# A change to a kernel

A Trainium2 kernel in Tile for eight cores. Each change is traced through the code before it is run; then its result is given, and at the end why.

## The inputs

From the reference program:

~~~python
kernel_name = 'mk_recurrent_d1_jaxref_r4_cca3bb'
~~~

The reference program's inputs, by name, type and shape, before any split over the cores:

~~~text
L0_attn_x: bfloat16 [4, 512, 512]
L0_attn_W_Q: bfloat16 [16, 512, 128]
L0_attn_W_K: bfloat16 [16, 512, 128]
L0_attn_W_V: bfloat16 [16, 512, 128]
L0_attn_W_O: bfloat16 [16, 128, 512]
L0_attn_b_Q: bfloat16 [16, 128]
L0_attn_b_K: bfloat16 [16, 128]
L0_attn_b_V: bfloat16 [16, 128]
L0_attn_b_O: bfloat16 [512]
L0_ffn_gate_w: bfloat16 [1408, 512]
L0_ffn_up_w: bfloat16 [1408, 512]
L0_ffn_down_w: bfloat16 [512, 1408]
L0_ffn_gate_s: bfloat16 [1408]
L0_ffn_up_s: bfloat16 [1408]
L0_ffn_down_s: bfloat16 [512]
~~~

## The kernel

This version passes the check below.

~~~python
import math
import concourse.bass as bass
import concourse.libnrt as libnrt
from concourse import mybir
from concourse.masks import make_identity
from concourse.replica_groups import get_dma_mask_from_physical
AF = mybir.ActivationFunctionType
ALU = mybir.AluOpType
AX = mybir.AxisListType
ET = mybir.EngineType
BF = mybir.dt.bfloat16
F32 = mybir.dt.float32
ALL = ("core_a", "core_b", "hbm")
NH = 8
NI = 176
NC_I = 11
SC = 1.0 / math.sqrt(128.0)
LO, HI = 1e-25, 1e20
def input_shard_spec():
    return {
        "L0_attn_x": (("core_a", "core_b"), None, None),
        "L0_attn_W_Q": ("hbm", None, None),
        "L0_attn_W_K": ("hbm", None, None),
        "L0_attn_W_V": ("hbm", None, None),
        "L0_attn_W_O": ("hbm", None, None),
        "L0_attn_b_Q": ("hbm", None),
        "L0_attn_b_K": ("hbm", None),
        "L0_attn_b_V": ("hbm", None),
        "L0_ffn_gate_w": (ALL, None),
        "L0_ffn_up_w": (ALL, None),
        "L0_ffn_down_w": (ALL, None),
        "L0_ffn_gate_s": (ALL,),
        "L0_ffn_up_s": (ALL,),
        "L0_ffn_down_s": (ALL,),
    }
def _target(arm, r):
    node = arm.pa.node_id
    lg = arm.logical - arm.logical % 8 + r
    pa = libnrt.PhysicalAddress.from_phys(libnrt.logical_to_physical_core_id(lg, node), node)
    return pa, get_dma_mask_from_physical(arm.pa.phys, pa.phys)
def _nbits(m):
    return bin(m).count("1")
def kernel(tc, ins, outs):
    nc = tc.nc
    I = {k[3:]: v for k, v in ins.items()}
    out = outs[0]
    x = I["attn_x"]
    with tc.sbuf_pool(name="const", bufs=1) as cp, tc.sbuf_pool(name="work", bufs=3) as wp, \
            tc.psum_pool(name="ps", bufs=2) as pp:
        x_sb = cp.tile([128, 4, 512], BF, name="x_sb")
        xm = cp.tile([128, 2, 512], BF, name="xm")
        vec = cp.tile([16, 128], BF, name="vec")
        gw = cp.tile([88, 2, 512], BF, name="gw")
        uw = cp.tile([88, 2, 512], BF, name="uw")
        raw = cp.tile([128, 2, 4, 176], BF, name="raw")
        gub = cp.tile([128, 2, 176], BF, name="gub")
        dw = cp.tile([64, 1408], BF, name="dw")
        fsc = cp.tile([64, 1], BF, name="fsc")
        fsf = cp.tile([64, 1], F32, name="fsf")
        WQ = cp.tile([128, NH, 512], BF, name="WQ")
        WK = cp.tile([128, NH, 512], BF, name="WK")
        WV = cp.tile([128, NH, 512], BF, name="WV")
        WO = cp.tile([128, NH, 512], BF, name="WO")
        bO = cp.tile([128, 512], BF, name="bO")
        mine = cp.tile([128, 2112], BF, name="mine")
        every = cp.tile([128, 8, 2112], BF, name="every")
        xn = cp.tile([128, 4, 512], BF, name="xn")
        xnT = cp.tile([128, 4, 512], BF, name="xnT")
        xnTm = cp.tile([128, 4, 256], BF, name="xnTm")
        bVb = cp.tile([128, NH, 128], BF, name="bVb")
        acc = cp.tile([128, 4, 512], F32, name="acc")
        sp = cp.tile([128, 4, 512], BF, name="sp")
        srecv = cp.tile([128, 2, 512], BF, name="srecv")
        stot = cp.tile([128, 2, 512], BF, name="stot")
        gr = cp.tile([128, 8, 2, 512], BF, name="gr")
        for t, eng in ((0, nc.sync), (3, nc.scalar), (1, nc.sync), (2, nc.sync)):
            eng.dma_start(out=x_sb[:, t, :], in_=x[0, 128 * t:128 * t + 128, :])
        for w, wname in ((gw, "ffn_gate_w"), (uw, "ffn_up_w")):
            nc.sync.dma_start(out=w[:], in_=I[wname].rearrange("(a p) d -> p a d", a=2))
        def wload(dst, name, lo, hi):
            nc.sync.dma_start(out=dst[:, lo:hi, :],
                              in_=I[name][lo:hi].rearrange("h (p c) e -> p h (c e)", p=128))
        for lo, hi in ((0, 1), (1, 2), (2, 4), (4, 6), (6, 8)):
            wload(WQ, "attn_W_Q", lo, hi)
            wload(WK, "attn_W_K", lo, hi)
            wload(WV, "attn_W_V", lo, hi)
            if lo == 0:
                for k, bname in enumerate(("attn_b_Q", "attn_b_K")):
                    nc.sync.dma_start(out=vec[8 * k:8 * k + 8, :], in_=I[bname][:, :])
                nc.sync.dma_start(out=bVb[:], in_=I["attn_b_V"].rearrange("(o h) e -> o h e", o=1).broadcast_to([128, NH, 128]))
                for k, sname in enumerate(("ffn_gate_s", "ffn_up_s")):
                    nc.sync.dma_start(out=gub[:, k, :],
                                      in_=I[sname].rearrange("(o i) -> o i", o=1).broadcast_to([128, 176]))
            if lo == 1:
                nc.sync.dma_start(out=dw[:], in_=I["ffn_down_w"][:, :])
            nc.sync.dma_start(out=WO[:, lo:hi, :], in_=I["attn_W_O"][lo:hi].rearrange("h e d -> e h d"))
        nc.sync.dma_start(out=bO[:], in_=I["attn_b_O"].rearrange("(o d) -> o d", o=1).broadcast_to([128, 512]))
        warm = cp.tile([128, 128], BF, name="warm")
        nc.vector.memset(warm[:], 0.0)
        tiny = cp.tile([128, 1], F32, name="tiny")
        nc.vector.memset(tiny[:], 1.0)
        mhalf = cp.tile([128, 1], F32, name="mhalf")
        nc.vector.memset(mhalf[:], -0.5)
        ident = cp.tile([128, 128], BF, name="ident")
        mv = cp.tile([128, 4, 2], F32, name="mv")
        rstd = cp.tile([128, 4], F32, name="rstd")
        ve = cp.tile([128, 4], F32, name="ve")
        nmean = cp.tile([128, 1], F32, name="nmean")
        bcol = cp.tile([128, 16], F32, name="bcol")
        stt = [cp.tile([128, 6], F32, name=f"st{t}") for t in range(3)]
        scr = cp.tile([128, 512], BF, name="scr")
        etiny = cp.tile([128, 2], F32, name="etiny")
        def warmup(n):
            pwm = pp.tile([128, 128], F32, name="z", bufs=1)
            for _ in range(n):
                nc.tensor.matmul(pwm[:], warm[:], warm[:], start=True, stop=True)
        def bn(t):
            nc.vector.bn_stats(stt[t][:], x_sb[:, t, :])
        def aggr(t):
            nc.vector.bn_aggr(mv[:, t, :], stt[t][:])
        def rsq(t):
            eng = nc.gpsimd if t in (1, 3) else nc.vector
            eng.tensor_scalar(out=ve[:, t:t + 1], in0=mv[:, t, 1:2], scalar1=1e-5, scalar2=None, op0=ALU.add)
            nc.gpsimd.tensor_tensor(out=rstd[:, t:t + 1], in0=ve[:, t:t + 1], in1=mhalf[:], op=ALU.pow)
        def apply(t):
            nc.vector.tensor_scalar(out=xn[:, t, :], in0=x_sb[:, t, :], scalar1=mv[:, t, 0:1],
                                    scalar2=rstd[:, t:t + 1], op0=ALU.subtract, op1=ALU.mult)
        def act_mean(t):
            nc.scalar.activation(scr[:], x_sb[:, t, :], AF.Copy, scale=1.0 / 512, accum_out=mv[:, t, 0:1])
            nc.scalar.mul(nmean[:], mv[:, t, 0:1], -1.0 / math.sqrt(512.0))
        def act_var(t):
            nc.scalar.activation(scr[:], x_sb[:, t, :], AF.Square, bias=nmean[:], scale=1.0 / math.sqrt(512.0),
                                 accum_out=mv[:, t, 1:2])
        pxs = {}
        def xtr(t):
            px = pxs[t] = (pp.tile([128, 4, 128], BF, name="pt") if t in (0, 3) else
                           pp.tile([128, 4, 128], BF, name="z", bufs=1))
            xv = xn[:, t, :].rearrange("p (d c) -> p d c", c=4)
            for c in range(4):
                nc.tensor.transpose(px[:, c, :], xv[:, :, c], ident[:])
        def xev(t, eng):
            (nc.vector.tensor_copy if eng == "v" else nc.scalar.copy)(out=xnT[:, :, 128 * t:128 * t + 128], in_=pxs[t][:])
        p0 = {}
        def proj0(t):
            lo, hi = 128 * t, 128 * t + 128
            for nm, W in (("q", WQ), ("k", WK), ("v", WV)):
                if nm not in p0:
                    p0[nm] = pp.tile([128, 512], F32, name="s", bufs=3)
                for c in range(4):
                    w, xx = W[:, 0, 128 * c:128 * c + 128], xnT[:, c, lo:hi]
                    if nm == "v":
                        w, xx = xx, w
                    nc.tensor.matmul(p0[nm][:, lo:hi], w, xx, start=c == 0, stop=c == 3)
        pgu = [pp.tile([128, 4, 256], BF, name="pj") for _ in range(2)]
        def gu_tr(k, a):
            wv = (gw, uw)[k][:, a, :].rearrange("p (d c) -> p d c", c=4)
            for c in range(4):
                nc.tensor.transpose(pgu[k][:, c, 88 * a:88 * a + 88], wv[:, :, c], ident[0:88, 0:88])
        def gu_ev(k):
            nc.scalar.copy(out=raw[:, k, :, :], in_=pgu[k][:, :, 0:176])
        def gu_scale(k):
            nc.gpsimd.tensor_tensor(out=mine[:, 704 * k:704 * k + 704].rearrange("p (c i) -> p c i", c=4),
                                    in0=raw[:, k, :, :], in1=gub[:, k, :].unsqueeze(1).broadcast_to([128, 4, 176]),
                                    op=ALU.mult)
        with tc.manual_schedule(engines={ET.PE, ET.DVE, ET.Activation, ET.Pool}):
            nc.scalar.activation(etiny[:, 0:1], tiny[:], AF.Exp)
            make_identity(nc, ident[:])
            cap = cp.tile([128, 128], BF, name="cap")
            nc.gpsimd.memset(cap[:], 3e38)
            nc.gpsimd.affine_select(out=cap[:], in_=cap[:], pattern=[[1, 128]], compare_op=ALU.is_ge, fill=0.0,
                                    base=0, channel_multiplier=-1)
            warmup(36)
            act_mean(3)
            bn(0)
            aggr(0)
            rsq(0)
            bn(1)
            aggr(1)
            rsq(1)
            apply(0)
            act_var(3)
            rsq(3)
            gu_tr(0, 0)
            xtr(0)
            bn(2)
            xev(0, "a")
            gu_tr(0, 1)
            gu_tr(1, 0)
            gu_tr(1, 1)
            apply(1)
            aggr(2)
            rsq(2)
            mask = cp.tile([128, 512], BF, name="mask")
            nc.gpsimd.memset(mask[:], 0.0)
            nc.gpsimd.affine_select(out=mask[:, 384:512], in_=mask[:, 384:512], pattern=[[-1, 128]],
                                    compare_op=ALU.is_ge, fill=1e30, base=0, channel_multiplier=1)
            pid_p = nc.gpsimd.partition_id()
            half_p = pid_p % 2
            nc.gpsimd.dma_start(out=fsc[:], in_=I["ffn_down_s"].rearrange("(p a) -> p a", a=1))
            nc.gpsimd.dma_start(out=xm[:], in_=x[0, bass.ds(half_p * 256, 256), :].rearrange("(t p) d -> p t d", p=128))
            xtr(1)
            proj0(0)
            xev(1, "a")
            apply(3)
            xtr(3)
            proj0(1)
            xev(3, "a")
            gu_ev(0)
            gu_ev(1)
            apply(2)
            xtr(2)
            pv = pp.tile([128, 16], BF, name="pt")
            nc.tensor.transpose(pv[:], vec[:], ident[0:16, 0:16])
            xev(2, "v")
            proj0(3)
            nc.vector.tensor_scalar(out=bcol[:, 0:8], in0=pv[:, 0:8], scalar1=SC, scalar2=None, op0=ALU.mult)
            nc.vector.tensor_copy(out=bcol[:, 8:16], in_=pv[:, 8:16])
            proj0(2)
        def ffn_scale():
            gu_scale(0)
            gu_scale(1)
            nc.gpsimd.tensor_copy(out=fsf[:], in_=fsc[:])
            dv = dw[:].rearrange("p (r i) -> p r i", r=8)
            for lo, hi, i0, i1 in ((0, 1024, 0, 128), (1024, 1408, 128, 176)):
                nc.gpsimd.tensor_scalar(out=ds_[:, lo:hi].rearrange("p (r i) -> p r i", r=8), in0=dv[:, :, i0:i1],
                                        scalar1=fsf[:], scalar2=None, op0=ALU.mult)
        def ffn_down():
            pw = pp.tile([128, NC_I, 64], BF, name="pt")
            for c in range(NC_I):
                nc.tensor.transpose(pw[:, c, :], ds_[:, 128 * c:128 * c + 128], ident[0:64, 0:64])
            nc.scalar.copy(out=mine[:, 1408:2112].rearrange("p (c h) -> p c h", c=NC_I), in_=pw[:])
        ds_ = cp.tile([64, 1408], BF, name="ds_")
        ffn_scale()
        with tc.collective(replica_groups=[list(range(8))], shared_outs=[every[:], srecv[:], gr[:]], sems=5) as cc:
            sW, sS, sA, sB, sC = cc.sems
            ev = every
            left = cp.tile([128, 2, 4, 384], BF, name="left")
            ones = cp.tile([128, 1], BF, name="ones")
            nc.gpsimd.memset(ones[:], 1.0)
            ri = cp.tile([128, 4 * NH], F32, name="ri")
            TOFF = (0, 512, 896, 1152)
            st_ = {h: {} for h in range(NH)}
            def proj_q(h):
                pq = pp.tile([128, 512], F32, name="pj")
                for c in range(4):
                    nc.tensor.matmul(pq[:], WQ[:, h, 128 * c:128 * c + 128], xnT[:, c, :], start=c == 0, stop=c == 3)
                return pq
            def evac_q(h, pq):
                QT = wp.tile([128, 512], BF, name="QT")
                nc.scalar.activation(QT[:], pq[:], AF.Identity, bias=bcol[:, h:h + 1], scale=SC)
                st_[h]["QT"] = QT
            def proj_k(h):
                pk = pp.tile([128, 512], F32, name="pj")
                for c in range(4):
                    nc.tensor.matmul(pk[:], WK[:, h, 128 * c:128 * c + 128], xnT[:, c, :], start=c == 0, stop=c == 3)
                evac_k(h, pk)
            def evac_k(h, pk):
                KT = wp.tile([128, 512], BF, name="KT")
                nc.scalar.activation(KT[:], pk[:], AF.Identity, bias=bcol[:, 8 + h:9 + h])
                st_[h]["KT"] = KT
            def proj_v(h):
                pvv = pp.tile([128, 4, 128], F32, name="pj")
                for t in range(4):
                    for c in range(4):
                        nc.tensor.matmul(pvv[:, t, :], xnT[:, c, 128 * t:128 * t + 128],
                                         WV[:, h, 128 * c:128 * c + 128], start=c == 0, stop=c == 3)
                evac_v(h, pvv[:])
            def evac_v(h, pvv):
                V = st_[h]["V"] = wp.tile([128, 4, 128], BF, name="V")
                nc.vector.tensor_tensor(out=V[:], in0=pvv, in1=bVb[:, h, :].unsqueeze(1).broadcast_to([128, 4, 128]), op=ALU.add)
            def scores(h, js):
                d = st_[h]
                if "PT" not in d:
                    d["PT"] = wp.tile([128, 1280], BF, name="PT", bufs=2)
                PT = d["PT"]
                o0, o1 = TOFF[js[0]], TOFF[js[-1]] + 512 - 128 * js[-1]
                ps = pp.tile([128, 512], F32, name="s", bufs=3)
                for j in js:
                    n = 512 - 128 * j
                    o = TOFF[j] - o0
                    nc.tensor.matmul(ps[:, o:o + n], d["KT"][:, 128 * j:128 * j + 128], d["QT"][:, 128 * j:512],
                                     start=True, stop=True)
                nc.scalar.activation(PT[:, o0:o1], ps[:, 0:o1 - o0], AF.Exp)
                for j in js:
                    nc.vector.tensor_tensor(out=PT[:, TOFF[j]:TOFF[j] + 128], in0=PT[:, TOFF[j]:TOFF[j] + 128],
                                            in1=cap[:], op=ALU.min)
            def sums(h):
                PT = st_[h]["PT"]
                sm = st_[h]["sm"] = wp.tile([128, 384], BF, name="sm", bufs=2)
                nc.gpsimd.tensor_tensor(out=sm[:], in0=PT[:, 128:512], in1=PT[:, 512:896], op=ALU.add)
                nc.gpsimd.tensor_tensor(out=sm[:, 128:384], in0=sm[:, 128:384], in1=PT[:, 896:1152], op=ALU.add)
                nc.gpsimd.tensor_tensor(out=sm[:, 256:384], in0=sm[:, 256:384], in1=PT[:, 1152:1280], op=ALU.add)
            def rowsum(h):
                pr = pp.tile([128, 4], F32, name="pt")
                for i in range(4):
                    src = st_[h]["sm"][:, 128 * i - 128:128 * i] if i else st_[h]["PT"][:, 0:128]
                    nc.tensor.matmul(pr[:, i:i + 1], src, ones[:], start=True, stop=True)
                nc.vector.reciprocal(ri[:, 4 * h:4 * h + 4], pr[:])
            def pvmm(h):
                d = st_[h]
                pz = pp.tile([128, 512], F32, name="z", bufs=1)
                for j in range(4):
                    n = 512 - 128 * j
                    nc.tensor.matmul(pz[:, 128 * j:512], d["V"][:, j, :], d["PT"][:, TOFF[j]:TOFF[j] + n],
                                     start=j == 0, stop=j == 3)
                d["zT"] = wp.tile([128, 512], BF, name="zT", bufs=2)
                nc.scalar.copy(out=d["zT"][:], in_=pz[:])
            def w_o(h, ts, r=None):
                for t in ts:
                    pw = pp.tile([128, 512], F32, name="pt")
                    nc.tensor.matmul(pw[:], st_[h]["zT"][:, 128 * t:128 * t + 128], WO[:, h, :], start=True, stop=True)
                    dst = (sp if h == NH - 1 else acc)[:, t, :]
                    sc = 1.0 if r is None else r[:, 4 * h + t:4 * h + t + 1]
                    if h == 0:
                        nc.vector.tensor_scalar(out=dst, in0=pw[:], scalar1=sc, scalar2=None, op0=ALU.mult)
                    else:
                        nc.vector.scalar_tensor_tensor(out=dst, in0=pw[:], scalar=sc, in1=acc[:, t, :], op0=ALU.mult, op1=ALU.add)
            def safe_attention():
                POFF = (0, 128, 384, 768)
                for h in range(NH):
                    evac_q(h, proj_q(h))
                    proj_k(h)
                    proj_v(h)
                    d = st_[h]
                    P = wp.tile([128, 1280], BF, name="P", bufs=2)
                    PT = wp.tile([128, 1280], BF, name="PT", bufs=2)
                    mn, rs, rc = (wp.tile([128, 4], F32, name=nm) for nm in ("mn", "rs", "rc"))
                    for i in range(4):
                        n = 128 * (i + 1)
                        ps = pp.tile([128, 512], F32, name="s", bufs=3)
                        nc.tensor.matmul(ps[:, :n], d["QT"][:, 128 * i:128 * i + 128], d["KT"][:, :n], start=True, stop=True)
                        nc.vector.scalar_tensor_tensor(out=ps[:, :n], in0=ps[:, :n], scalar=-1.0, in1=mask[:, 512 - n:512],
                                                       op0=ALU.mult, op1=ALU.add)
                        nc.vector.tensor_reduce(out=mn[:, i:i + 1], in_=ps[:, :n], op=ALU.min, axis=AX.X)
                        nc.scalar.activation(P[:, POFF[i]:POFF[i] + n], ps[:, :n], AF.Exp, bias=mn[:, i:i + 1], scale=-1.0,
                                             accum_out=rs[:, i:i + 1])
                    nc.vector.reciprocal(rc[:], rs[:])
                    for i in range(4):
                        n = 128 * (i + 1)
                        nc.vector.tensor_scalar(out=P[:, POFF[i]:POFF[i] + n], in0=P[:, POFF[i]:POFF[i] + n],
                                                scalar1=rc[:, i:i + 1], scalar2=None, op0=ALU.mult)
                    for js in ((0, 1), (2, 3)):
                        o0, o1 = TOFF[js[0]], TOFF[js[-1]] + 512 - 128 * js[-1]
                        pa = pp.tile([128, 1024], BF, name="pt")
                        for j in js:
                            for i in range(j, 4):
                                o = TOFF[j] - o0 + 128 * (i - j)
                                nc.tensor.transpose(pa[:, o:o + 128], P[:, POFF[i] + 128 * j:POFF[i] + 128 * j + 128], ident[:])
                        nc.vector.tensor_copy(out=PT[:, o0:o1], in_=pa[:, 0:o1 - o0])
                    d["PT"] = PT
                    pvmm(h)
                    w_o(h, range(4))
            def check_sums():
                ok = cp.tile([128, 2, 4 * NH], F32, name="ok")
                okb = cp.tile([128, 1], BF, name="okb")
                flag = cp.tile([1, 1], mybir.dt.int32, name="flag")
                nc.vector.tensor_scalar(out=ok[:, 0, :], in0=ri[:], scalar1=LO, scalar2=None, op0=ALU.is_ge)
                nc.vector.scalar_tensor_tensor(out=ok[:, 1, :], in0=ri[:], scalar=HI, in1=ok[:, 0, :], op0=ALU.is_le, op1=ALU.mult)
                nc.vector.tensor_reduce(out=okb[:], in_=ok[:, 1, :], op=ALU.min, axis=AX.X)
                pf = pp.tile([1, 1], F32, name="pt")
                nc.tensor.matmul(pf[:], okb[:], ones[:], start=True, stop=True)
                nc.vector.tensor_scalar(out=flag[:], in0=pf[:], scalar1=127.5, scalar2=None, op0=ALU.is_lt)
                return flag
            with tc.manual_schedule(engines={ET.PE, ET.DVE, ET.Activation}):
                evac_q(0, p0["q"])
                evac_k(0, p0["k"])
                evac_v(0, p0["v"][:].rearrange("p (t e) -> p t e", t=4))
                evac_q(1, proj_q(1))
                scores(0, (0,))
                scores(0, (1,))
                proj_k(1)
                scores(0, (2, 3))
                proj_v(1)
            sums(0)
            for h in range(1, NH):
                last = h == NH - 1
                scores(h, (0,))
                scores(h, (1,))
                if h > 1:
                    w_o(h - 2, (2,), ri)
                if not last:
                    evac_q(h + 1, proj_q(h + 1))
                scores(h, (2, 3))
                sums(h)
                if h > 1:
                    w_o(h - 2, (3,), ri)
                pvmm(h - 1)
                if not last:
                    proj_k(h + 1)
                rowsum(h - 1)
                if h == 2:
                    ffn_down()
                    nW = cc.remote_dma_broadcast_einops(every[:], mine[:], remote_sem=sW, repeat="R p f -> S p R f")
                w_o(h - 1, (0,), ri)
                if not last:
                    proj_v(h + 1)
                w_o(h - 1, (1,), ri)
                if h == 5:
                    cc.wait_inc(sW, nW, acquire=[every[:]])
                    nc.gpsimd.tensor_copy(out=xnTm[:], in_=xnT[:, :, bass.ds(half_p * 256, 256)])
                    for k in range(2):
                        for q in range(4):
                            o = 704 * k + 176 * q + 128
                            nc.gpsimd.tensor_copy(out=left[:, k, q, :].rearrange("p (r j) -> p r j", r=8), in_=ev[:, :, o:o + 48])
            hds = {}
            def gate_up(tt, g):
                tk = slice(128 * tt, 128 * tt + 128)
                if g == 0:
                    hds[tt] = wp.tile([128, NC_I, 128], BF, name="hd", bufs=2)
                hd = hds[tt]
                c0 = 4 * g
                cs = range(c0, min(c0 + 4, NC_I))
                w = 128 * len(cs)
                pg = pp.tile([128, 512], F32, name="s", bufs=3)
                if tt == 0:
                    pu = pp.tile([128, 512], F32, name="pj")
                else:
                    pu = pp.tile([128, 512], F32, name="pt")
                for k, pd in enumerate((pg, pu)):
                    for n, c in enumerate(cs):
                        for q in range(4):
                            wt = (ev[:, c, 704 * k + 176 * q:704 * k + 176 * q + 128] if c < 8
                                  else left[:, k, q, 128 * (c - 8):128 * (c - 7)])
                            nc.tensor.matmul(pd[:, 128 * n:128 * n + 128], wt, xnTm[:, q, tk], start=q == 0, stop=q == 3)
                sg = wp.tile([128, 512], BF, name="sg")
                nc.scalar.activation(sg[:, :w], pg[:, :w], AF.Silu)
                nc.vector.tensor_tensor(out=hd[:, c0:c0 + len(cs), :].rearrange("p c t -> p (c t)"), in0=pu[:, :w],
                                        in1=sg[:, :w], op=ALU.mult)
            def down(tt):
                pieces = ((0, 512, sA),) if tt == 0 else ((0, 256, sB), (256, 512, sC))
                for c0, c1, sem in pieces:
                    w = c1 - c0
                    pdn = pp.tile([128, 512], F32, name="pj")
                    for c in range(NC_I):
                        nc.tensor.matmul(pdn[:, :w], hds[tt][:, c, :],
                                         ev[:, c0 // 64:c1 // 64, 1408 + 64 * c:1408 + 64 * c + 64],
                                         start=c == 0, stop=c == NC_I - 1)
                    gg = wp.tile([128, 512], BF, name="gg")
                    nc.scalar.activation(gg[:, :w], pdn[:, :w], AF.Silu)
                    nc.vector.tensor_tensor(out=gg[:, :w], in0=gg[:, :w], in1=stot[:, tt, c0:c1], op=ALU.mult)
                    nc.vector.tensor_tensor(out=gr[:, 0, tt, c0:c1], in0=gg[:, :w], in1=xm[:, tt, c0:c1], op=ALU.add)
                for arm in tc.SwitchCoreId([ET.Pool, ET.SP], n=128):
                    me = arm.logical % 8
                    for c0, c1, sem in pieces:
                        if me:
                            pa, m = _target(arm, 0)
                            cc.remote_dma(gr[:, me, tt, c0:c1], gr[:, 0, tt, c0:c1], remote_sem=sem, pid=pa.pnc,
                                          routing_id=pa.rid, dma_engine_mask=m)
                        else:
                            yo = gr[:, :, tt, c0:c1]
                            tot = 0
                            for r in range(1, 8):
                                pa, _ = _target(arm, r)
                                tot += _nbits(get_dma_mask_from_physical(pa.phys, arm.pa.phys))
                            cc.wait_inc(sem, tot, acquire=[yo])
                            nc.sync.dma_start(
                                out=out.rearrange("b (s t p) d -> t p (b s) d", s=2, t=2)[tt][:, :, c0:c1], in_=yo)
            L = NH - 1
            pvmm(L)
            rowsum(L)
            w_o(L - 1, (2, 3), ri)
            nc.scalar.activation(etiny[:, 1:2], ri[:, 4 * L + 3:4 * L + 4], AF.Silu)
            flag = check_sums()
            w_o(L, (0, 1), ri)
            gate_up(0, 0)
            w_o(L, (2, 3), ri)
            engs = (ET.PE, ET.DVE, ET.Activation)
            bad = nc.values_load(flag[:], engines=engs, min_val=0, max_val=1,
                                 skip_runtime_bounds_check_because="flag is the result of a comparison")
            for arm in tc.Switch({e: bad for e in engs}, 2):
                if arm == 1:
                    safe_attention()
                gate_up(0, 1)
                gate_up(0, 2)
            spb = cp.tile([128, 2, 512], BF, name="spb")
            for arm in tc.SwitchCoreId([ET.Pool], n=128):
                me = arm.logical % 8
                pa, m = _target(arm, me ^ 1)
                oh = 1 - (me & 1)
                cc.remote_dma(srecv[:], sp[:, 2 * oh:2 * oh + 2, :], remote_sem=sS, pid=pa.pnc, routing_id=pa.rid,
                              dma_engine_mask=m)
                cc.wait_inc(sS, _nbits(m), acquire=[srecv[:]])
            for t in range(2):
                own = sp[:, bass.ds(half_p * 2 + t, 1), :].rearrange("p t d -> p (t d)")
                nc.gpsimd.tensor_tensor(out=spb[:, t, :], in0=own, in1=bO[:], op=ALU.add)
            gate_up(1, 0)
            nc.vector.tensor_tensor(out=stot[:], in0=spb[:], in1=srecv[:], op=ALU.add)
            down(0)
            gate_up(1, 1)
            gate_up(1, 2)
            down(1)
~~~

## The check

Each version is built for the chip and then run in the instruction-level simulator with its race detector on. The run must end, and the outputs must be finite and agree with the reference within bounds. A version can fail by a data race, a semaphore race, a deadlock, NaN or inf, wrong values, a read of memory that it has not written, or a refusal by the build. The simulator fills memory that was never written with NaN and refuses most reads of bytes that still belong to an earlier tile. Tile gives a tile its slot at its first write; tiles of one tag take their slots in the order in which the code first writes them, while other ready work may be reordered; a deadlock over slots is found when the kernel is built.

## Change 1, to the kernel above

~~~diff
--- before.py
+++ after.py
@@ -293,6 +293,11 @@
             def rowsum(h):
                 pr = pp.tile([128, 4], F32, name="pt")
                 for i in range(4):
+                    if "sm" not in st_[h]:
+                        for j in range(i + 1):
+                            o = TOFF[j] + 128 * (i - j)
+                            nc.tensor.matmul(pr[:, i:i + 1], st_[h]["PT"][:, o:o + 128], ones[:], start=j == 0, stop=j == i)
+                        continue
                     src = st_[h]["sm"][:, 128 * i - 128:128 * i] if i else st_[h]["PT"][:, 0:128]
                     nc.tensor.matmul(pr[:, i:i + 1], src, ones[:], start=True, stop=True)
                 nc.vector.reciprocal(ri[:, 4 * h:4 * h + 4], pr[:])
@@ -350,13 +355,14 @@
                     d["PT"] = PT
                     pvmm(h)
                     w_o(h, range(4))
-            def check_sums():
-                ok = cp.tile([128, 2, 4 * NH], F32, name="ok")
-                okb = cp.tile([128, 1], BF, name="okb")
-                flag = cp.tile([1, 1], mybir.dt.int32, name="flag")
+            ok = cp.tile([128, 2, 4 * NH], F32, name="ok")
+            okb = cp.tile([128, 1], BF, name="okb")
+            flag = cp.tile([1, 1], mybir.dt.int32, name="flag")
+            def check_a():
                 nc.vector.tensor_scalar(out=ok[:, 0, :], in0=ri[:], scalar1=LO, scalar2=None, op0=ALU.is_ge)
                 nc.vector.scalar_tensor_tensor(out=ok[:, 1, :], in0=ri[:], scalar=HI, in1=ok[:, 0, :], op0=ALU.is_le, op1=ALU.mult)
                 nc.vector.tensor_reduce(out=okb[:], in_=ok[:, 1, :], op=ALU.min, axis=AX.X)
+            def check_b():
                 pf = pp.tile([1, 1], F32, name="pt")
                 nc.tensor.matmul(pf[:], okb[:], ones[:], start=True, stop=True)
                 nc.vector.tensor_scalar(out=flag[:], in0=pf[:], scalar1=127.5, scalar2=None, op0=ALU.is_lt)
@@ -371,29 +377,24 @@
                 proj_k(1)
                 scores(0, (2, 3))
                 proj_v(1)
-            sums(0)
-            for h in range(1, NH):
-                last = h == NH - 1
+            for h in range(1, NH - 1):
                 scores(h, (0,))
                 scores(h, (1,))
                 if h > 1:
                     w_o(h - 2, (2,), ri)
-                if not last:
-                    evac_q(h + 1, proj_q(h + 1))
+                evac_q(h + 1, proj_q(h + 1))
                 scores(h, (2, 3))
                 sums(h)
                 if h > 1:
                     w_o(h - 2, (3,), ri)
                 pvmm(h - 1)
-                if not last:
-                    proj_k(h + 1)
+                proj_k(h + 1)
                 rowsum(h - 1)
                 if h == 2:
                     ffn_down()
                     nW = cc.remote_dma_broadcast_einops(every[:], mine[:], remote_sem=sW, repeat="R p f -> S p R f")
                 w_o(h - 1, (0,), ri)
-                if not last:
-                    proj_v(h + 1)
+                proj_v(h + 1)
                 w_o(h - 1, (1,), ri)
                 if h == 5:
                     cc.wait_inc(sW, nW, acquire=[every[:]])
@@ -403,29 +404,31 @@
                             o = 704 * k + 176 * q + 128
                             nc.gpsimd.tensor_copy(out=left[:, k, q, :].rearrange("p (r j) -> p r j", r=8), in_=ev[:, :, o:o + 48])
             hds = {}
-            def gate_up(tt, g):
+            def gu_mm(tt, g, k):
+                if g == 0 and k == 0:
+                    hds[tt] = wp.tile([128, NC_I, 128], BF, name="hd", bufs=2)
                 tk = slice(128 * tt, 128 * tt + 128)
-                if g == 0:
-                    hds[tt] = wp.tile([128, NC_I, 128], BF, name="hd", bufs=2)
-                hd = hds[tt]
-                c0 = 4 * g
-                cs = range(c0, min(c0 + 4, NC_I))
-                w = 128 * len(cs)
-                pg = pp.tile([128, 512], F32, name="s", bufs=3)
-                if tt == 0:
-                    pu = pp.tile([128, 512], F32, name="pj")
-                else:
-                    pu = pp.tile([128, 512], F32, name="pt")
-                for k, pd in enumerate((pg, pu)):
-                    for n, c in enumerate(cs):
-                        for q in range(4):
-                            wt = (ev[:, c, 704 * k + 176 * q:704 * k + 176 * q + 128] if c < 8
-                                  else left[:, k, q, 128 * (c - 8):128 * (c - 7)])
-                            nc.tensor.matmul(pd[:, 128 * n:128 * n + 128], wt, xnTm[:, q, tk], start=q == 0, stop=q == 3)
+                cs = range(4 * g, min(4 * g + 4, NC_I))
+                pd = pp.tile([128, 512], F32, name="s", bufs=3) if k == 0 else \
+                    pp.tile([128, 512], F32, name="pj" if tt == 0 else "pt")
+                for n, c in enumerate(cs):
+                    for q in range(4):
+                        wt = (ev[:, c, 704 * k + 176 * q:704 * k + 176 * q + 128] if c < 8
+                              else left[:, k, q, 128 * (c - 8):128 * (c - 7)])
+                        nc.tensor.matmul(pd[:, 128 * n:128 * n + 128], wt, xnTm[:, q, tk], start=q == 0, stop=q == 3)
+                return pd
+            def gu_act(tt, g, pg):
+                w = 128 * min(4, NC_I - 4 * g)
                 sg = wp.tile([128, 512], BF, name="sg")
                 nc.scalar.activation(sg[:, :w], pg[:, :w], AF.Silu)
-                nc.vector.tensor_tensor(out=hd[:, c0:c0 + len(cs), :].rearrange("p c t -> p (c t)"), in0=pu[:, :w],
-                                        in1=sg[:, :w], op=ALU.mult)
+                return sg
+            def gu_mul(tt, g, pu, sg):
+                n = min(4, NC_I - 4 * g)
+                nc.vector.tensor_tensor(out=hds[tt][:, 4 * g:4 * g + n, :].rearrange("p c t -> p (c t)"), in0=pu[:, :128 * n],
+                                        in1=sg[:, :128 * n], op=ALU.mult)
+            def gate_up(tt, g):
+                pg, pu = gu_mm(tt, g, 0), gu_mm(tt, g, 1)
+                gu_mul(tt, g, pu, gu_act(tt, g, pg))
             def down(tt):
                 pieces = ((0, 512, sA),) if tt == 0 else ((0, 256, sB), (256, 512, sC))
                 for c0, c1, sem in pieces:
@@ -456,22 +459,40 @@
                             nc.sync.dma_start(
                                 out=out.rearrange("b (s t p) d -> t p (b s) d", s=2, t=2)[tt][:, :, c0:c1], in_=yo)
             L = NH - 1
-            pvmm(L)
-            rowsum(L)
-            w_o(L - 1, (2, 3), ri)
-            nc.scalar.activation(etiny[:, 1:2], ri[:, 4 * L + 3:4 * L + 4], AF.Silu)
-            flag = check_sums()
-            w_o(L, (0, 1), ri)
-            gate_up(0, 0)
-            w_o(L, (2, 3), ri)
+            with tc.manual_schedule(engines={ET.PE, ET.DVE, ET.Activation}):
+                scores(L, (0,))
+                scores(L, (1,))
+                w_o(L - 2, (2,), ri)
+                pg0 = gu_mm(0, 0, 0)
+                scores(L, (2, 3))
+                w_o(L - 2, (3,), ri)
+                pvmm(L - 1)
+                rowsum(L - 1)
+                nc.scalar.activation(etiny[:, 1:2], ri[:, 4 * L - 1:4 * L], AF.Silu)
+                pu0 = gu_mm(0, 0, 1)
+                w_o(L - 1, (0,), ri)
+                rowsum(L)
+                sg0 = gu_act(0, 0, pg0)
+                pvmm(L)
+                w_o(L - 1, (1,), ri)
+                check_a()
+                pg1 = gu_mm(0, 1, 0)
+                w_o(L - 1, (2,), ri)
+                flag = check_b()
+                w_o(L - 1, (3,), ri)
+                gu_mul(0, 0, pu0, sg0)
+                sg1 = gu_act(0, 1, pg1)
+                pu1 = gu_mm(0, 1, 1)
+                w_o(L, (0, 1, 2, 3), ri)
+                gu_mul(0, 1, pu1, sg1)
             engs = (ET.PE, ET.DVE, ET.Activation)
             bad = nc.values_load(flag[:], engines=engs, min_val=0, max_val=1,
                                  skip_runtime_bounds_check_because="flag is the result of a comparison")
             for arm in tc.Switch({e: bad for e in engs}, 2):
                 if arm == 1:
                     safe_attention()
-                gate_up(0, 1)
                 gate_up(0, 2)
+                gate_up(1, 0)
             spb = cp.tile([128, 2, 512], BF, name="spb")
             for arm in tc.SwitchCoreId([ET.Pool], n=128):
                 me = arm.logical % 8
@@ -483,9 +504,8 @@
             for t in range(2):
                 own = sp[:, bass.ds(half_p * 2 + t, 1), :].rearrange("p t d -> p (t d)")
                 nc.gpsimd.tensor_tensor(out=spb[:, t, :], in0=own, in1=bO[:], op=ALU.add)
-            gate_up(1, 0)
+            gate_up(1, 1)
             nc.vector.tensor_tensor(out=stot[:], in0=spb[:], in1=srecv[:], op=ALU.add)
             down(0)
-            gate_up(1, 1)
             gate_up(1, 2)
             down(1)
~~~

### Trace

1. Hunks in order.
 - `rowsum`: when `st_[h]` has no `"sm"`, column sums come straight from `PT` blocks. Touches `pr` (tag pt), PE only.
 - `check_sums` is split into `check_a` and `check_b`. Tiles `ok`, `okb` and `flag` are declared outside.
 - Head loop: `sums(0)` is removed, the range becomes 1..6, and the `if not last` guards go.
 - `gate_up` is split into `gu_mm`, `gu_act` and `gu_mul`. Tags s, pj/pt, sg, hd.
 - Tail: head 7 plus `gate_up` groups (0,0) and (0,1) go into a manual block on PE, DVE and Activation. The Switch arms now run `gate_up(0, 2)` and `gate_up(1, 0)`.
 - After the Switch: `gate_up(1, 1)` before `stot`, and `gate_up(1, 2)` after `down(0)`.

2. `rowsum` without `sm`. This holds for h=0 and h=7, since `sums` now runs for h=1..6 only. Does `o = TOFF[j] + 128 * (i - j)` hit the right block? i=0: j=0, o=0. i=2: j=0 gives 256, j=1 gives 512+128=640, j=2 gives 896. i=3, j=3: 1152. Block j begins at query 128j, so query block i lies at 128(i-j). Those are the same pieces `sums` added up.
 Accumulation: for i=2 the flags are start at j=0 and stop at j=2. The PSUM page of the Trainium skill says a `first_mm` clears bits over the bank, not data. Column i is finished before column i+1 starts, so earlier columns keep their values. Legal and correct.

3. Is `PT` complete when read? For h=7 all three `scores(L, ...)` calls precede `rowsum(L)`, and the exp and the `cap` minimum are tracked accesses of `PT`. For h=0, `scores(0, (2, 3))` lies in the earlier block and `rowsum(0)` comes at h=1. The reads are ordered.

4. Head loop by hand. h=1: scores, projections for 2, `pvmm(0)`, `rowsum(0)`, `w_o(0, 0 and 1)`. h=5: `w_o(3, 2 and 3)`, `w_o(4, 0 and 1)`, then the gather wait and the `left` copies. h=6: projections for 7, `w_o(4, 2 and 3)`, `pvmm(5)`, `rowsum(5)`, `w_o(5, 0 and 1)`.
 Left for the tail are `w_o(5, 2 and 3)`, all of head 6 and all of head 7. The block issues (5,2), (5,3), (6,0), (6,1), (6,2), (6,3), (7,0..3). No (head, t) pair is missing or doubled, and head 7 writes `sp` after head 6 updates `acc`.

5. `check_a` and `check_b`. `ri` has 32 columns, and `rowsum(6)` and `rowsum(7)` fill 24..31 before `check_a`. `return flag` stays as the unchanged last line of `check_b`, and `flag` there is a closure name. The `etiny` activation reads column 27, written by `rowsum(6)`. Every byte has a writer first.

6. Could the manual block deadlock over slots? Orders:
 PE: S0, S1, W52, pg0, S23, W53, PV6, RS6, pu0, W60, RS7, PV7, W61, pg1, W62, check matmul, W63, pu1, W70..W73.
 ACT: exp0, exp1, exp23, zT6, etiny, sg0, zT7, sg1.
 DVE: min0, min1, 52, min2, min3, 53, rec6, 60, rec7, 61, check_a, 62, flag, 63, mul(0,0), 70..73, mul(0,1).
 Tag s (3): S0, S1 and pg0 take three. S23 needs S0's, freed by exp0. pg1 needs S1's, freed by exp1. Both are early on ACT.
 Tag pt (2): RS7 needs RS6's slot, freed by rec6. The check matmul needs W61's, freed by 61. W63 needs W62's, freed by 62. W70 needs the check's, freed by flag. W72 needs W70's, freed by 70, which follows mul(0,0); that needs only pu0 and sg0, both earlier.
 Tag pj (2): pu0 and pu1 are two tiles, and the head-7 projections were evacuated in the loop. Tag z (1): PV7 needs zT6, ahead of sg0 on ACT.
 The check matmul needs `okb` from check_a, which needs rec7, from RS7, earlier on PE. No cycle.

7. SBUF rotation. `zT` of head 7 takes head 5's slot, last read by W53. `PT` of head 7 takes head 5's, last read in loop trip 6. `sg` has three slots. All free in time.

8. `gate_up` operands: `pg` and `pu` are PSUM. `gu_mul` has one PSUM input and one SBUF input, legal on VectorE. Width for g=2 is 128*3=384 in both helpers. `hds[0]` is made once, at g=0, k=0, outside the Switch, so groups 0 and 1 before it and group 2 within either arm write the same tile.

9. `gate_up(1, 0)` within the arms. The loop `for arm in tc.Switch({e: bad for e in engs}, 2):` runs its body for arm 0 and arm 1, as `if arm == 1:` shows. Both trips reach
 `if g == 0 and k == 0: hds[tt] = wp.tile([128, NC_I, 128], BF, name="hd", bufs=2)`.
 So trip 0 makes tile A and writes chunks 0..3. Trip 1 makes tile B, writes its chunks 0..3, and leaves `hds[1]` = B. Before the change, `gate_up(1, 0)` stood after the Switch and was traced once.

10. What follows uses B only: `gate_up(1, 1)` writes B chunks 4..7, `gate_up(1, 2)` writes 8..10, and `down(1)` reads `hds[tt][:, c, :]` for c=0..10.
 At run time `flag` is 0 for ordinary sums, so arm 0 executes: A's chunks 0..3 are written and B's are not. `down(1)` then reads B chunks 0..3 without any executed write of B.

11. Do A and B share bytes? Tag hd has two slots. `hds[0]` holds one until `down(0)`. A takes the other and has no reader, so it may be released after its multiply, and B probably takes that slot. Then the bytes hold the right numbers, but as A's data, and the check refuses most reads of bytes that still belong to an earlier tile. If the slots differ, B's chunks hold stale or unwritten bytes. How the builder joins tiles made in separate arms is not printed, and the Trainium skill does not say; unification would be the only escape.

12. Remaining places. `gate_up(1, 1)` uses s and pt, free after the Switch. `stot` is still written before `down(0)`. The `sS` exchange and the `sA`, `sB`, `sC` counts are unaltered.

13. Weighing. The arithmetic, head order and slot order of the manual block hold. The one fault is `hds[1]` created once per arm and read afterwards through the arm-1 tile, while arm 0 runs. It is met in `down(1)` on the ordinary path. The likely form is a refused read of another tile's bytes; a pass through the shared slot remains possible.

Verdict before the run: it reads memory that it has not written, or goes out of bounds (chance of passing: 27 in 100).

### Result

The version read memory that it had not written, or went out of bounds.

~~~text
concourse.bass_interp.WorkerFailure: Worker process crashed during simulation: 1 (exit code 1), 2 (exit code 1), 3 (exit code 1), 4 (exit code 1), 5 (exit code 1), 6 (exit code 1), 7 (exit code 1), 8 (exit code 1)
Worker 1 raised RuntimeError: Attempt to read data for sbuf tensor hd_1947 (id: 180) accessed memory that's potentially conflicting with
- hd_1112 (line 409, id: 105)
(The other workers' errors are in this exception's `raised`, and on stderr.)
~~~

## Trying a fix

Steps 9 to 11 found this: `hd_1947` (id 180) fits arm 1's tile, read by `down(1)`; `hd_1112` (line 409, id 105) is likely arm 0's, whose write executed. Both arms must share one `hds[1]`; here it is created and first written before the Switch, as `hds[0]` already is.

~~~diff
--- before.py
+++ after.py
@@ -406,5 +406,5 @@
             hds = {}
             def gu_mm(tt, g, k):
-                if g == 0 and k == 0:
+                if tt not in hds:
                     hds[tt] = wp.tile([128, NC_I, 128], BF, name="hd", bufs=2)
                 tk = slice(128 * tt, 128 * tt + 128)
@@ -486,4 +486,6 @@
                 w_o(L, (0, 1, 2, 3), ri)
                 gu_mul(0, 1, pu1, sg1)
+                hds[1] = wp.tile([128, NC_I, 128], BF, name="hd", bufs=2)
+                nc.vector.memset(hds[1][:, 0, :], 0.0)
             engs = (ET.PE, ET.DVE, ET.Activation)
             bad = nc.values_load(flag[:], engines=engs, min_val=0, max_val=1,
~~~

The memset on chunk 0 gives the tile its slot on the common path; both arms then overwrite chunks 0..3 of that one tile, and `down(1)` reads it. Tag hd still has two tiles for two slots, so nothing waits for a release. The memset and the multiply are both on VectorE and ordered by their overlap. What remains is a second fault after the Switch that the refused read hid; the slot orders recounted there show none. Chance of passing: 84 in 100.

The patched version passed the check.

The run confirms that one `hds[1]`, made before the Switch, removes the refused read; the patched version was not run on a chip. The patch cures the fault and keeps `gate_up(1, 0)` in both arms, at the price of one small memset on VectorE. It is not shown here that the first write also had to come before the Switch. Arm 1 does not run on ordinary sums.

## Why change 1 failed

The rule that decides the case comes from the stated check: most reads of bytes that still belong to an earlier tile are refused. A tile made in the traced body of a Switch is a separate tile for each arm, and a Python name keeps the last one, whichever arm runs. Before change 1, `gate_up(1, 0)` stood after the Switch and was traced once, so every write and read of `hds[1]` went to the same tile.

On a chip (not run) the shared slot would probably hold arm 0's correct numbers; whether the reader waits for arm 0's write is not printed.

The trace in hindsight. The forecast was right. Step 9 decided it, and step 10 followed the tile to its reader. Step 11 rested on a guess about slots ("B probably takes that slot") and on unseen handling of arms; the reported conflict settles both: the two tiles overlap, and the builder does not unite them. The escape kept open in steps 11 and 13 is closed. The pass of the patched version supports steps 2 to 7 and the operands and widths of step 8 on the path that ran: the new `rowsum` sums, the head order and the manual block's slot order stand there unchanged, with one memset added at the block's end.

To carry over. When work moves into a Switch body that is traced once per arm, check whether it creates a tile that code after the join reads through a Python name; such a tile has to be one tile for all arms, for example one made before the Switch.
